# Edge-convolution kernel prologue: source-index and destination padding, the sortedness flag, and the order of the batch-norm statistics work across the engines

A Trainium2 kernel in raw Bass, reviewed for correctness before it was run.

## The reference

~~~python
import numpy as np
import jax
import jax.numpy as jnp
def _softmax(x, axis=-1):
    return jax.nn.softmax(x, axis=axis)
def _gelu(x):
    return jax.nn.gelu(x, approximate=True)
def _silu(x):
    return jax.nn.silu(x)
def _sigmoid(x):
    return jax.nn.sigmoid(x)
def _layernorm(x, axis=-1, eps=1e-05):
    m = jnp.mean(x, axis=axis, keepdims=True)
    v = jnp.var(x, axis=axis, keepdims=True)
    return (x - m) / jnp.sqrt(v + eps)
def _scatter_add(tgt, idx, src, axis=0):
    return tgt.at[idx].add(src)
def _segment_sum(src, seg, n):
    return jax.ops.segment_sum(src, seg, n)
kernel_name = 'mk_gnn_resnorm_d1_gnn_r8_6ab0a4'
def setup_inputs(seed: int=0):
    np.random.seed(seed)
    _w = jnp.asarray
    def _rec_inputs():
        import jax
        import jax.numpy as jnp
        _gk = jax.random.key(seed)
        x = -0.0005121 + 1.001 * jax.random.normal(jax.random.fold_in(_gk, 1), (6250, 64), jnp.float32)
        src = jax.random.randint(jax.random.fold_in(_gk, 2), (200000,), 0, 6250, jnp.int32)
        dst = jax.random.randint(jax.random.fold_in(_gk, 3), (200000,), 0, 6250, jnp.int32)
        _o = jnp.argsort(dst, stable=True)
        src = src[_o]
        dst = dst[_o]
        return (x, src, dst)
    x, src, dst = _rec_inputs()
    def _L0_gnn_setup():
        import jax, jax.numpy as jnp
        import numpy as np
        N_NODES = 6250
        N_EDGES = 100000
        IN_CH = 64
        HID = 128
        OUT_CH = 64
        BN_EPS = 1e-05
        key = jax.random.key(seed)
        k = jax.random.split(key, 6)
        x = jax.random.normal(k[0], (N_NODES, IN_CH), dtype=jnp.float32)
        edge_index = jax.random.randint(k[1], (2, N_EDGES), 0, N_NODES, dtype=jnp.int64)
        gamma = jnp.ones((IN_CH,), dtype=jnp.float32)
        beta = jnp.zeros((IN_CH,), dtype=jnp.float32)
        W1 = jax.random.normal(k[2], (2 * IN_CH, HID), dtype=jnp.float32) * 0.05
        b1 = jnp.zeros((HID,), dtype=jnp.float32)
        W2 = jax.random.normal(k[3], (HID, OUT_CH), dtype=jnp.float32) * 0.05
        b2 = jnp.zeros((OUT_CH,), dtype=jnp.float32)
        return {'x': x, 'edge_index': edge_index, 'gamma': gamma, 'beta': beta, 'W1': W1, 'b1': b1, 'W2': W2, 'b2': b2}
    _L0_gnn_all = _L0_gnn_setup()
    _L0_gnn_in = {k: v for k, v in _L0_gnn_all.items() if k in ('gamma', 'beta', 'W1', 'b1', 'W2', 'b2')}
    del _L0_gnn_all
    return {'x': x, 'src': src, 'dst': dst, 'L0_gnn_gamma': _L0_gnn_in['gamma'], 'L0_gnn_beta': _L0_gnn_in['beta'], 'L0_gnn_W1': _L0_gnn_in['W1'], 'L0_gnn_b1': _L0_gnn_in['b1'], 'L0_gnn_W2': _L0_gnn_in['W2'], 'L0_gnn_b2': _L0_gnn_in['b2']}
def reference(x, src, dst, L0_gnn_gamma, L0_gnn_beta, L0_gnn_W1, L0_gnn_b1, L0_gnn_W2, L0_gnn_b2):
    import jax
    import jax.numpy as jnp
    def _L0_gnn_ref(x, edge_index, gamma, beta, W1, b1, W2, b2):
        import jax, jax.numpy as jnp
        import numpy as np
        N_NODES = 6250
        N_EDGES = 100000
        IN_CH = 64
        HID = 128
        OUT_CH = 64
        BN_EPS = 1e-05
        mean = jnp.mean(x, axis=0)
        var = jnp.mean(jnp.square(x - mean), axis=0)
        xn = (x - mean) * jax.lax.rsqrt(var + BN_EPS) * gamma + beta
        src = edge_index[0]
        dst = edge_index[1]
        xi = xn[dst]
        xj = xn[src]
        feat = jnp.concatenate([xi, xj - xi], axis=-1)
        h = jax.nn.relu(feat @ W1 + b1)
        msg = h @ W2 + b2
        agg = jax.ops.segment_max(msg, dst, num_segments=N_NODES)
        agg = jnp.where(jnp.isfinite(agg), agg, 0.0)
        return jax.nn.relu(agg)
    edge_index = jnp.stack([src, dst])
    x = _layernorm(x + _L0_gnn_ref(x, edge_index, L0_gnn_gamma, L0_gnn_beta, L0_gnn_W1, L0_gnn_b1, L0_gnn_W2, L0_gnn_b2), axis=-1)
    return x
_drawn_inputs = setup_inputs
def setup_inputs(seed=0):
    import zlib
    import numpy as np
    out = dict(_drawn_inputs(seed))
    spreads = {'L0_gnn_gamma': (1.0, 0.2),
     'L0_gnn_beta': (0.0, 0.504),
     'L0_gnn_b1': (0.0, 0.1),
     'L0_gnn_b2': (0.0, 0.1)}
    factors = {}
    for name, (base, spread) in spreads.items():
        noise = np.random.default_rng([zlib.crc32(name.encode()), seed]).standard_normal(out[name].shape)
        drawn = base * np.exp(spread * noise) if base else spread * noise
        out[name] = jnp.asarray(drawn.astype(out[name].dtype))
    for name, factor in factors.items():
        out[name] = (out[name] * factor).astype(out[name].dtype)
    return out
~~~

## The kernel before

This version passed the check below.

~~~python
import concourse.bass as bass
import concourse.mybir as mybir
import numpy as np
from contextlib import ExitStack
def edge_conv_program(nc, x, src, dst, gamma, beta, W1, b1, W2, b2, out):
    f32, i32, bf16 = mybir.dt.float32, mybir.dt.int32, mybir.dt.bfloat16
    ALU, ACT, AX = mybir.AluOpType, mybir.ActivationFunctionType, mybir.AxisListType
    P = 128
    N, C = x.shape
    E = src.shape[0]
    HID = W1.shape[1]
    TG = 4
    GE = TG * P
    SG = 7
    ST = SG * TG
    SE = SG * GE
    NSB = -(-E // (2 * SE)) * 2
    ITERS, IG = NSB // 2, 2 * SG
    EP = NSB * SE
    PAD = EP - E
    TILES = EP // P
    GT0, GT = PAD // P, -(-E // P)
    TB = -(-TILES // P)
    PART = PAD % P
    FIRST = -(-PAD // P)
    SKIP = [t for t in range(PAD // P) if t % TG < TG - 1]
    PN = max(p for p in range(1, P + 1) if N % p == 0)
    TN = N // PN
    C1 = C + 1
    SMID = (NSB - 2) // 16 * 16
    SCALE = -(2.0 ** 112)
    EPS = 1e-5
    CREDIT_DMA = 16
    AT_ACC, AT_CENTRE, AT_STD, AT_NORM = [SG + 1, IG + 1], [SG + 3, IG + 1], [SG + 3, IG + 1], [SG + 4, IG + 1]
    GATHER_CUTS = [(0, SG // 3), (SG // 3, 2 * SG // 3), (2 * SG // 3, SG)]
    ROWS0 = [16 * (TG - sum(t // TG == k for t in SKIP)) for k in range(IG)]
    ND = 6
    KT = GE // NSB
    assert N >= P and PAD + 1 < SE and TILES > P >= 2 * ST and -(-ST // KT) <= 4
    keys_dram = nc.dram_tensor("keys_dram", [NSB, SE + 1], bf16, kind="Internal").ap()
    dst_dram = nc.dram_tensor("dst_dram", [EP], i32, kind="Internal").ap()
    ctx = ExitStack()
    with ctx:
        def sb(name, shape, dt=f32):
            return ctx.enter_context(nc.sbuf_tensor(name, shape, dt))
        def pb(name, shape, dt=f32):
            return ctx.enter_context(nc.psum_tensor(name, shape, dt))
        def sem(name):
            return ctx.enter_context(nc.semaphore(name))
        ident = sb("ident", [P, P])
        ones = sb("ones", [P, P])
        eps_col = sb("eps_col", [P, 1])
        slot_col = sb("slot_col", [P, 1])
        slot_row = sb("slot_row", [P, P])
        src_t = sb("src_t", [P, TB, P], i32)
        src_f = sb("src_f", [P, TB, P])
        src_ix = sb("src_ix", [P, TB * P], i32)
        dst_r = sb("dst_r", [NSB, SE + 2], i32)
        win_col = sb("win_col", [NSB, 1])
        keys = sb("keys", [NSB, SE + 1], bf16)
        step = sb("step", [NSB, SE + 1], bf16)
        last_r = sb("last_r", [NSB, SE])
        last_key = sb("last_key", [P, ST, NSB])
        first_dst = sb("first_dst", [1, NSB + 1], i32)
        win0 = sb("win0", [1, NSB + 1], i32)
        win_step = sb("win_step", [1, NSB])
        moved = sb("moved", [1, NSB])
        carry_col = sb("carry_col", [P, NSB])
        slot_key = sb("slot_key", [P, 1])
        slot_keys = sb("slot_keys", [P, P])
        order_col = sb("order_col", [NSB, 1])
        order = sb("order", [1, 4])
        in_order = sb("in_order", [1, 1], i32)
        xn = sb("xn", [P, TN, C])
        xc = sb("xc", [P, TN, C])
        part = sb("part", [P, C])
        part_sq = sb("part_sq", [P, C])
        mean_b = sb("mean_b", [P, C])
        w_raw = sb("w_raw", [P, HID])
        w_a = sb("w_a", [P, HID])
        w_cat = sb("w_cat", [P, HID])
        w2 = sb("w2", [HID, C])
        b1c = sb("b1c", [HID, 1])
        bias1 = sb("bias1", [HID, 1])
        b2b = sb("b2b", [P, C])
        gam = sb("gam", [P, 1])
        bet = sb("bet", [P, 1])
        bn = sb("bn", [P, 6])
        ix = [sb(f"ix{u}", [P, ST], i32) for u in range(2)]
        xs = sb("xs", [P, IG, TG, C])
        KB0 = 16
        kb = [sb(f"kb{u}", [P, KB0 + SE], bf16) for u in range(2)]
        xwin = [sb(f"xwin{u}", [P, C]) for u in range(2)]
        xw = [sb(f"xw{u}", [P, 3, C], bf16) for u in range(2)]
        xw_rest = sb("xw_rest", [P, C])
        onehot = sb("onehot", [P, 2, GE], bf16)
        reset = sb("reset", [C, SG, GE], bf16)
        feat = sb("feat", [P, 2, GE])
        hid = sb("hid", [HID, 2, GE])
        runmax = sb("runmax", [C, 2, GE])
        rows = sb("rows", [P, 2, TG, C1])
        pick = sb("pick", [P, 2, TG, P])
        shift = sb("shift", [P, P])
        acc = sb("acc", [P, C1])
        res = sb("res", [P, C])
        cen = sb("cen", [P, C])
        cen_sq = sb("cen_sq", [P, C])
        norm = sb("norm", [P, 5])
        y = sb("y", [P, C])
        best = sb("best", [C1, 1 + N])
        pair_dst = sb("pair_dst", [P, 1], i32)
        pair_ix = sb("pair_ix", [P, 2], i32)
        pair = sb("pair", [P, 2, C])
        dst_row = sb("dst_row", [1, P], i32)
        col_row = sb("col_row", [1, P], i32)
        msg = sb("msg", [C1, P])
        ps_feat = pb("ps_feat", [P, 2, GE])
        ps_hid = pb("ps_hid", [HID, 2, GE])
        ps_msg = pb("ps_msg", [P, 2, GE])
        ps_rows = pb("ps_rows", [P, GE])
        ps_acc = pb("ps_acc", [P, GE])
        ps_src = [ps_feat[:, 0, 0:P], ps_feat[:, 1, 0:P], ps_hid[:, 0, 0:P], ps_hid[:, 1, 0:P]]
        ps_last = [ps_feat[:, 0, :], ps_feat[:, 1, :], ps_hid[:, 0, :], ps_hid[:, 1, :]]
        ps_order = ps_msg[0:1, 0, 0:NSB]
        ps_sum = ps_msg[:, 1, 0:C]
        ps_var = ps_rows[:, 0:2]
        ps_moved = ps_acc[:, 0:NSB]
        ps_bias = ps_acc[:, 0:1]
        LAST_CUTS = [(b, b * KT, min(ST, (b + 1) * KT)) for b in range(-(-ST // KT))]
        consts_ready = sem("consts_ready")
        ones_ready = sem("ones_ready")
        skip_ready = sem("skip_ready")
        src_pad_ready, pads_ready = sem("src_pad_ready"), sem("pads_ready")
        src_first, src_in = sem("src_first"), sem("src_in")
        dst_in, x_in, win_in, par_in = sem("dst_in"), sem("x_in"), sem("win_in"), sem("par_in")
        keys_out = sem("keys_out")
        src_f_ready, src_ps, src_ix_ready = sem("src_f_ready"), sem("src_ps"), sem("src_ix_ready")
        keys_ready = sem("keys_ready")
        last_r_ready, last_ps, last_ready = sem("last_r_ready"), sem("last_ps"), sem("last_ready")
        g_dst_out, g_dst_in, g_ix, g_pair_in = sem("g_dst_out"), sem("g_dst_in"), sem("g_ix"), sem("g_pair_in")
        g_feat_ps, g_feat, g_hid_ps, g_hid = sem("g_feat_ps"), sem("g_feat"), sem("g_hid_ps"), sem("g_hid")
        g_msg_ps, g_msg, g_merged = sem("g_msg_ps"), sem("g_msg"), sem("g_merged")
        g_block, g_col = sem("g_block"), sem("g_col")
        order_ready, order_ps, flag_ready = sem("order_ready"), sem("order_ps"), sem("flag_ready")
        part_ready, sum_ps, xc_ready, sq_ready, var_ps = sem("part_ready"), sem("sum_ps"), sem("xc_ready"), sem("sq_ready"), sem("var_ps")
        std_in, std_ready = sem("std_in"), sem("std_ready")
        fold_ready, bias_ps, weights_ready = sem("fold_ready"), sem("bias_ps"), sem("weights_ready")
        slot_keys_ready = sem("slot_keys_ready")
        dve_step = sem("dve_step")
        ix_first = sem("ix_first")
        ix_in = [sem(f"ix_in{u}") for u in range(2)]
        rows_in = [sem(f"rows_in{k}") for k in range(IG)]
        key_in = [sem(f"key_in{u}") for u in range(2)]
        xwin_in = [sem(f"xwin_in{u}") for u in range(2)]
        split_step = sem("split_step")
        onehot_ready, reset_ready = sem("onehot_ready"), sem("reset_ready")
        feat_ps, feat_sb = sem("feat_ps"), sem("feat_sb")
        hid_ps, hid_sb = sem("hid_ps"), sem("hid_sb")
        msg_ps, run_ready = sem("msg_ps"), sem("run_ready")
        rows_ps, rows_sb, pick_ready = sem("rows_ps"), sem("rows_sb"), sem("pick_ready")
        moved_ready, moved_ps, carry_ready, shift_ready = sem("moved_ready"), sem("moved_ps"), sem("carry_ready"), sem("shift_ready")
        acc_ps, acc_sb = sem("acc_ps"), sem("acc_sb")
        end_step, end_sq, end_std, y_ready, y_out = sem("end_step"), sem("end_sq"), sem("end_std"), sem("y_ready"), sem("y_out")
        block = ctx.enter_context(nc.Block())
        def overlapped(ap, start, rows_, width, stride):
            return bass.AP(tensor=ap.tensor, offset=start, ap=[[stride, rows_], [1, width]])
        def node_blocks(eng, body):
            with eng.Fori(0, N // P) as b:
                body(b, b * P)
            if N % P:
                body(N // P, N - P)
        @block.sync
        def _(sp):
            def edge(tile):
                return tile * P - PAD
            sp.wait_ge(src_pad_ready, 2)
            sp.dma_start(src_t[FIRST:P, 0, :], src[edge(FIRST):edge(P)].rearrange("(t i) -> t i", i=P)).then_inc(src_first, 16)
            if PART:
                sp.dma_start(src_t[FIRST - 1:FIRST, 0, PART:P], src[0:P - PART].rearrange("(t i) -> t i", t=1)).then_inc(src_first, 16)
            whole = TILES // P
            if whole > 1:
                sp.dma_start(src_t[:, 1:whole, :],
                             src[edge(P):edge(whole * P)].rearrange("(b t i) -> t b i", t=P, i=P)).then_inc(src_in, 16)
            if TILES % P:
                sp.dma_start(src_t[0:TILES % P, whole, :], src[edge(whole * P):E].rearrange("(t i) -> t i", i=P)).then_inc(src_in, 16)
            sp.wait_ge(pads_ready, 2)
            sp.dma_start(dst_r[0:1, 1 + PAD:SE + 2], overlapped(dst, 0, 1, SE + 1 - PAD, SE)).then_inc(dst_in, 16)
            if SMID:
                sp.dma_start(dst_r[1:1 + SMID, :], overlapped(dst, SE - PAD - 1, SMID, SE + 2, SE)).then_inc(dst_in, 16)
            sp.dma_start(dst_r[1 + SMID:NSB - 1, :],
                         overlapped(dst, (1 + SMID) * SE - PAD - 1, NSB - 2 - SMID, SE + 2, SE)).then_inc(dst_in, 16)
            sp.dma_start(dst_r[NSB - 1:NSB, 0:SE + 1], overlapped(dst, E - SE - 1, 1, SE + 1, SE)).then_inc(dst_in, 16)
            sp.dma_start(xn[0:PN, :, :], x.rearrange("(p t) c -> p t c", t=TN)).then_inc(x_in, 16)
            sp.wait_ge(keys_ready, 1)
            sp.dma_start(keys_dram, keys[:, :]).then_inc(keys_out, 16)
            sp.wait_ge(keys_out, 16)
            sp.wait_ge(src_ix_ready, TB)
            sp.wait_ge(flag_ready, 1)
            windowed = sp.value_load(in_order[0:1, 0:1], min_val=0, max_val=1)
            def load_keys(s, u):
                sp.dma_start(kb[u][:, KB0 - 1:KB0 + SE],
                             keys_dram[bass.ds(s, 1), :].to_broadcast([P, SE + 1])).then_inc(key_in[u], 16)
            def load_window(s, u):
                first = sp.value_load(win0[0:1, bass.ds(s, 1)], min_val=0, max_val=N - P)
                sp.dma_start(xwin[u][:, :], x[bass.ds(first, P), :]).then_inc(xwin_in[u], 16)
            def store_window(s):
                first = sp.value_load(win0[0:1, bass.ds(s, 1)], min_val=0, max_val=N - P)
                sp.wait_ge(y_ready, s + 1)
                sp.dma_start(out[bass.ds(first, P), :], y[:, :]).then_inc(y_out, 16)
            with sp.If(windowed == 1):
                for u in range(2):
                    load_keys(u, u)
                    load_window(u, u)
                with sp.Fori(0, ITERS - 1) as it:
                    for u in range(2):
                        arrived = {n: sp.to_reg(it * (16 * TG) + n) for n in sorted(set(ROWS0[u * SG:(u + 1) * SG]))}
                        for g in range(SG):
                            sp.wait_ge(rows_in[u * SG + g], arrived[ROWS0[u * SG + g]])
                        sp.dma_start(ix[u][:, :], src_ix[:, bass.ds(it * (2 * ST) + (2 + u) * ST, ST)]).then_inc(ix_in[u], 16)
                        sp.wait_ge(reset_ready, it * IG + SG * (u + 1))
                        load_keys(it * 2 + (2 + u), u)
                        sp.wait_ge(end_step, it * (2 * ND) + (ND * (u + 1) + 2))
                        load_window(it * 2 + (2 + u), u)
                        store_window(it * 2 + u)
                for u in range(2):
                    store_window(NSB - 2 + u)
                sp.wait_ge(y_out, CREDIT_DMA + 16 * NSB)
            with sp.Else():
                sp.dma_start(dst_dram.rearrange("(s e) -> s e", e=SE), dst_r[:, 1:SE + 1]).then_inc(g_dst_out, 16)
                def node_block(b, first):
                    sp.wait_ge(end_step, b * ND + 2)
                    sp.dma_start(xwin[0][:, :], x[bass.ds(first, P), :]).then_inc(xwin_in[0], 16)
                    sp.wait_ge(y_ready, b + 1)
                    sp.dma_start(out[bass.ds(first, P), :], y[:, :]).then_inc(y_out, 16)
                node_blocks(sp, node_block)
                sp.wait_ge(y_out, CREDIT_DMA + 16 * -(-N // P))
        @block.gpsimd
        def _(pool):
            pool.memset(src_t[0:max(FIRST, 1), 0, :], 0).then_inc(src_pad_ready, 1)
            pool.memset(src_t[:, TB - 1, :], 0).then_inc(src_pad_ready, 1)
            pool.memset(ident[:, :], 0.0).then_inc(consts_ready, 1)
            pool.wait_ge(consts_ready, 1)
            pool.affine_select(out=ident[:, :], in_=ident[:, :], compare_op=ALU.not_equal, fill=1.0, base=0,
                               pattern=[[-1, P]], channel_multiplier=1).then_inc(consts_ready, 1)
            pool.iota(slot_col[:, :], pattern=[[0, 1]], base=1, channel_multiplier=1,
                      allow_small_or_imprecise_dtypes=True).then_inc(consts_ready, 1)
            pool.iota(slot_row[:, :], pattern=[[1, P]], base=1, channel_multiplier=0,
                      allow_small_or_imprecise_dtypes=True).then_inc(consts_ready, 1)
            def gather(it):
                later = not isinstance(it, int)
                for u in range(2):
                    for g0, g1 in GATHER_CUTS:
                        used = u * SG + g1
                        if later:
                            used = pool.to_reg(it * IG + used)
                            copied = pool.to_reg(it * 16)
                        pool.wait_ge(ix_first, 2)
                        pool.wait_ge(feat_ps, used)
                        if later:
                            pool.wait_ge(ix_in[u], copied)
                        for g in range(g0, g1):
                            for t in range(TG):
                                col = g * TG + t
                                if not later and u * ST + col in SKIP:
                                    continue
                                pool.indirect_dma_start(xs[:, u * SG + g, t, :], None, x[:, :],
                                                        bass.IndirectOffsetOnAxis(ap=ix[u][:, col:col + 1], axis=0))\
                                    .then_inc(rows_in[u * SG + g], 16)
            gather(0)
            pool.wait_ge(flag_ready, 1)
            windowed = pool.value_load(in_order[0:1, 0:1], min_val=0, max_val=1)
            with pool.If(windowed == 1):
                with pool.Fori(1, ITERS) as it:
                    gather(it)
            with pool.Else():
                with pool.Fori(0, GT) as i:
                    pool.wait_ge(g_dst_in, i * 32 + 32)
                    pool.wait_ge(g_merged, i * P + 1)
                    pool.tensor_copy(pair_ix[:, 0:1], src_ix[:, bass.ds(i + GT0, 1)]).then_inc(g_ix, 16)
                    pool.tensor_scalar(pair_ix[:, 1:2], pair_dst[:, :], 0.0, 0.0, ALU.add, ALU.max).then_inc(g_ix, 16)
                    pool.wait_ge(src_ix_ready, TB)
                    pool.wait_ge(g_ix, i * 32 + 32)
                    for side in range(2):
                        pool.indirect_dma_start(pair[:, side, :], None, x[:, :],
                                                bass.IndirectOffsetOnAxis(ap=pair_ix[:, side:side + 1], axis=0)).then_inc(g_pair_in, 16)
        @block.scalar
        def _(act):
            def take_acc(s):
                act.wait_ge(acc_ps, s * SG + SG)
                act.wait_ge(end_step, s * ND + 1)
                act.activation(acc[:, :], ps_acc[:, 0:C1], ACT.Copy).then_inc(acc_sb, 1)
            def deviation(s):
                act.wait_ge(end_step, s * ND + (ND + 5))
                act.activation(cen_sq[:, :], cen[:, :], ACT.Square, accum_out=norm[:, 2:3]).then_inc(end_sq, 1)
                act.wait_ge(end_sq, s + 1)
                act.activation(norm[:, 3:4], norm[:, 2:3], ACT.Sqrt, bias=eps_col[:, :], scale=1.0 / C).then_inc(end_std, 1)
            act.wait_ge(pads_ready, 3)
            act.dma_start(first_dst[:, 1:NSB], bass.AP(tensor=dst.tensor, offset=SE - PAD, ap=[[0, 1], [SE, NSB - 1], [1, 1]]),
                          allow_slow_non_contiguous=True).then_inc(win_in, 16)
            for h in range(2):
                act.dma_start(w_raw[h * C:(h + 1) * C, :], W1[C:2 * C, :]).then_inc(par_in, 16)
                act.dma_start(gam[h * C:(h + 1) * C, :], gamma.rearrange("(c a) -> c a", a=1)).then_inc(par_in, 16)
                act.dma_start(bet[h * C:(h + 1) * C, :], beta.rearrange("(c a) -> c a", a=1)).then_inc(par_in, 16)
            act.dma_start(w_a[C:2 * C, :], W1[0:C, :]).then_inc(par_in, 16)
            act.dma_start(w2[:, :], W2).then_inc(par_in, 16)
            act.dma_start(b1c[:, :], b1.rearrange("(c a) -> c a", a=1)).then_inc(par_in, 16)
            act.dma_start(b2b[:, :], b2.rearrange("(a c) -> a c", a=1).to_broadcast([P, C])).then_inc(par_in, 16)
            act.sem_inc(acc_sb, 1)
            act.sem_inc(end_step, ND)
            act.sem_inc(y_out, CREDIT_DMA)
            act.wait_ge(xc_ready, 1)
            act.activation(xc[0:PN, :, :], xc[0:PN, :, :], ACT.Square).then_inc(sq_ready, 1)
            for b, t0, t1 in LAST_CUTS:
                act.wait_ge(last_ps, b + 1)
                act.activation(last_key[:, t0:t1, :], ps_last[b][:, 0:(t1 - t0) * NSB].rearrange("p (t s) -> p t s", s=NSB),
                               ACT.Copy).then_inc(last_ready, 1)
            act.wait_ge(std_in, 1)
            act.activation(bn[:, 2:3], bn[:, 1:2], ACT.Sqrt).then_inc(std_ready, 1)
            act.wait_ge(weights_ready, 1)
            act.wait_ge(src_ix_ready, TB)
            act.wait_ge(ones_ready, 4)
            act.wait_ge(flag_ready, 1)
            windowed = act.value_load(in_order[0:1, 0:1], min_val=0, max_val=1)
            with act.If(windowed == 1):
                with act.Fori(0, ITERS) as it:
                    base = it * IG
                    for k in range(IG + 2):
                        if k < IG:
                            act.wait_ge(feat_ps, base + (IG + k + 1))
                            if k >= 2:
                                act.wait_ge(hid_ps, base + (k - 1))
                            act.activation(feat[:, k % 2, :], ps_feat[:, k % 2, :], ACT.Copy).then_inc(feat_sb, 1)
                        j = k - 2
                        if 0 <= j < IG:
                            act.wait_ge(rows_ps, base + (j + 1))
                            if j >= 2:
                                act.wait_ge(acc_ps, base + (j - 1))
                            act.activation(rows[:, j % 2, :, 0:C], ps_rows[:, 0:TG * C].rearrange("p (t c) -> p t c", c=C),
                                           ACT.Copy).then_inc(rows_sb, 1)
                        if k < IG:
                            act.wait_ge(hid_ps, base + (k + 1))
                            if k >= 2:
                                act.wait_ge(msg_ps, base + (k - 1))
                            act.activation(hid[:, k % 2, :], ps_hid[:, k % 2, :], ACT.Relu,
                                           bias=bias1[:, :]).then_inc(hid_sb, 1)
                        if k in AT_ACC:
                            take_acc(it * 2 + AT_ACC.index(k))
                        if k in AT_STD:
                            deviation(it * 2 + AT_STD.index(k))
            with act.Else():
                act.wait_ge(g_dst_out, 16)
                with act.Fori(0, GT) as i:
                    act.wait_ge(g_merged, i * P + 1)
                    act.dma_start(pair_dst[:, :], dst_dram[bass.ds(i * P + GT0 * P, P)].rearrange("(p a) -> p a", a=1)).then_inc(g_dst_in, 16)
                    act.dma_start(dst_row[:, :], dst_dram[bass.ds(i * P + GT0 * P, P)].rearrange("(a e) -> a e", a=1)).then_inc(g_dst_in, 16)
                    act.wait_ge(g_feat_ps, i + 1)
                    act.activation(feat[:, 0, 0:P], ps_feat[:, 0, 0:P], ACT.Copy).then_inc(g_feat, 1)
                    act.wait_ge(g_hid_ps, i + 1)
                    act.activation(hid[:, 0, 0:P], ps_hid[:, 0, 0:P], ACT.Relu, bias=bias1[:, :]).then_inc(g_hid, 1)
                def node_block(b, first):
                    take_acc(b)
                    deviation(b)
                node_blocks(act, node_block)
        @block.vector
        def _(dve):
            done = [0]
            def chain(ins):
                done[0] += 1
                ins.then_inc(dve_step, 1)
                dve.wait_ge(dve_step, done[0])
            def centre(s, u, loads):
                n0 = s * ND + ND
                dve.wait_ge(acc_sb, s + 2)
                dve.scalar_tensor_tensor(res[:, :], b2b[:, :], acc[:, C:C1], acc[:, 0:C], ALU.mult, ALU.add).then_inc(end_step, 1)
                dve.wait_ge(xwin_in[u], loads * 16)
                dve.wait_ge(end_step, n0 + 1)
                dve.scalar_tensor_tensor(res[:, :], res[:, :], 0.0, xwin[u][:, :], ALU.max, ALU.add).then_inc(end_step, 1)
                dve.wait_ge(end_step, n0 + 2)
                dve.tensor_reduce(norm[:, 0:1], res[:, :], AX.X, ALU.add).then_inc(end_step, 1)
                dve.wait_ge(end_step, n0 + 3)
                dve.tensor_scalar(norm[:, 1:2], norm[:, 0:1], 1.0 / C, None, ALU.mult).then_inc(end_step, 1)
                dve.wait_ge(end_step, n0 + 4)
                dve.tensor_scalar(cen[:, :], res[:, :], norm[:, 1:2], None, ALU.subtract).then_inc(end_step, 1)
            def normalise(s):
                dve.wait_ge(end_std, s + 1)
                dve.reciprocal(norm[:, 4:5], norm[:, 3:4]).then_inc(end_step, 1)
                dve.wait_ge(y_out, s * 16 + CREDIT_DMA)
                dve.wait_ge(end_step, s * ND + 2 * ND)
                dve.tensor_scalar(y[:, :], cen[:, :], norm[:, 4:5], None, ALU.mult).then_inc(y_ready, 1)
            dve.wait_ge(src_first, 32 if PART else 16)
            dve.tensor_copy(src_f[:, 0, :], src_t[:, 0, :]).then_inc(src_f_ready, 1)
            dve.wait_ge(src_ps, 1)
            for u in range(2):
                dve.tensor_copy(ix[u][:, :], ps_src[0][:, u * ST:(u + 1) * ST]).then_inc(ix_first, 1)
            chain(dve.memset(dst_r[:, :], N))
            dve.memset(dst_r[0:1, 0:1 + PAD], -1).then_inc(pads_ready, 2)
            dve.memset(first_dst[:, :], N - 1).then_inc(pads_ready, 1)
            dve.memset(runmax[:, 1, GE - 1:GE], SCALE)
            dve.memset(ones[:, :], 1.0).then_inc(ones_ready, 1)
            dve.memset(rows[:, :, :, C:C1], 1.0).then_inc(ones_ready, 1)
            dve.memset(eps_col[:, :], EPS).then_inc(ones_ready, 1)
            for t in SKIP:
                dve.memset(xs[:, t // TG, t % TG, :], 0.0).then_inc(skip_ready, 1)
            dve.memset(acc[:, :], 0.0).then_inc(ones_ready, 1)
            dve.sem_inc(g_merged, 1)
            dve.tensor_copy(src_ix[:, 0:P], ps_src[0]).then_inc(src_ix_ready, 1)
            dve.wait_ge(src_in, 16 * ((TILES // P > 1) + (TILES % P > 0)))
            dve.tensor_copy(src_f[:, 1:TB, :], src_t[:, 1:TB, :]).then_inc(src_f_ready, 1)
            for b in range(1, TB):
                dve.wait_ge(src_ps, b + 1)
                dve.tensor_copy(src_ix[:, b * P:(b + 1) * P], ps_src[b % 4]).then_inc(src_ix_ready, 1)
            dve.wait_ge(dst_in, 64 if SMID else 48)
            chain(dve.tensor_scalar(win_col[:, :], dst_r[:, 1:2], float(N - P), -1.0, ALU.min, ALU.add))
            chain(dve.memset(win_col[0:1, :], -1.0))
            dve.tensor_scalar(keys[:, :], dst_r[:, 0:SE + 1], win_col[:, :], SCALE, ALU.subtract, ALU.mult).then_inc(keys_ready, 1)
            chain(dve.tensor_tensor(step[:, :], dst_r[:, 1:SE + 2], dst_r[:, 0:SE + 1], ALU.subtract))
            dve.tensor_reduce(order_col[:, :], step[:, :], AX.X, ALU.min).then_inc(order_ready, 1)
            dve.wait_ge(win_in, 16)
            chain(dve.tensor_scalar(win0[:, :], first_dst[:, :], float(N - P), None, ALU.min))
            chain(dve.memset(win0[:, 0:1], 0))
            dve.memset(moved[:, 0:1], 0.0).then_inc(moved_ready, 1)
            dve.tensor_tensor(moved[:, 1:NSB], win0[:, 1:NSB], win0[:, 0:NSB - 1], ALU.subtract).then_inc(moved_ready, 1)
            chain(dve.tensor_tensor(win_step[:, :], first_dst[:, 1:NSB + 1], win0[:, 0:NSB], ALU.subtract))
            chain(dve.tensor_reduce(order[:, 0:1], win_step[:, :], AX.X, ALU.max))
            chain(dve.tensor_scalar(order[:, 1:2], order[:, 0:1], -1.0, float(P - 1), ALU.mult, ALU.add))
            dve.wait_ge(order_ps, 1)
            chain(dve.tensor_reduce(order[:, 2:3], ps_order, AX.X, ALU.min))
            chain(dve.tensor_tensor(order[:, 3:4], order[:, 1:2], order[:, 2:3], ALU.min))
            dve.tensor_scalar(in_order[:, :], order[:, 3:4], 0.0, None, ALU.is_ge).then_inc(flag_ready, 1)
            dve.wait_ge(consts_ready, 4)
            dve.tensor_scalar(slot_key[:, :], slot_col[:, :], SCALE, None, ALU.mult).then_inc(slot_keys_ready, 1)
            dve.tensor_scalar(slot_keys[:, :], slot_row[:, :], SCALE, None, ALU.mult).then_inc(slot_keys_ready, 1)
            dve.wait_ge(moved_ps, 1)
            dve.tensor_scalar(carry_col[:, :], ps_moved, -1.0, slot_col[:, :], ALU.mult, ALU.add).then_inc(carry_ready, 1)
            dve.wait_ge(x_in, 16)
            dve.tensor_reduce(part[0:PN, :], xn[0:PN, :, :].rearrange("p t c -> p c t"), AX.X, ALU.add).then_inc(part_ready, 1)
            dve.wait_ge(sum_ps, 1)
            chain(dve.tensor_scalar(mean_b[:, :], ps_sum, 1.0 / N, None, ALU.mult))
            dve.tensor_tensor(xc[0:PN, :, :], xn[0:PN, :, :],
                              mean_b[0:PN, :].rearrange("p (a c) -> p a c", a=1).to_broadcast([PN, TN, C]),
                              ALU.subtract).then_inc(xc_ready, 1)
            dve.scalar_tensor_tensor(last_r[:, :], step[:, 1:SE + 1], 0.0, keys[:, 1:SE + 1], ALU.is_gt, ALU.mult).then_inc(last_r_ready, 1)
            dve.wait_ge(sq_ready, 1)
            dve.tensor_reduce(part_sq[0:PN, :], xc[0:PN, :, :].rearrange("p t c -> p c t"), AX.X, ALU.add).then_inc(part_ready, 1)
            dve.wait_ge(var_ps, 1)
            dve.tensor_scalar(bn[:, 1:2], ps_var[:, 0:1], 1.0 / N, EPS, ALU.mult, ALU.add).then_inc(std_in, 1)
            chain(dve.tensor_scalar(bn[:, 0:1], ps_var[:, 1:2], 1.0 / N, None, ALU.mult))
            dve.wait_ge(std_ready, 1)
            dve.wait_ge(par_in, 160)
            chain(dve.reciprocal(bn[:, 3:4], bn[:, 2:3]))
            chain(dve.tensor_tensor(bn[:, 4:5], bn[:, 3:4], gam[:, :], ALU.mult))
            chain(dve.tensor_tensor(bn[:, 3:4], bn[:, 0:1], bn[:, 4:5], ALU.mult))
            chain(dve.tensor_tensor(bn[:, 5:6], bet[:, :], bn[:, 3:4], ALU.subtract))
            chain(dve.tensor_tensor(w_raw[C:2 * C, :], w_a[C:2 * C, :], w_raw[C:2 * C, :], ALU.subtract))
            dve.tensor_scalar(w_cat[:, :], w_raw[:, :], bn[:, 4:5], None, ALU.mult).then_inc(fold_ready, 1)
            dve.wait_ge(bias_ps, 1)
            dve.tensor_tensor(bias1[:, :], ps_bias, b1c[:, :], ALU.add).then_inc(weights_ready, 1)
            dve.wait_ge(slot_keys_ready, 2)
            dve.wait_ge(carry_ready, 1)
            dve.wait_ge(last_ready, len(LAST_CUTS))
            dve.wait_ge(flag_ready, 1)
            windowed = dve.value_load(in_order[0:1, 0:1], min_val=0, max_val=1)
            with dve.If(windowed == 1):
                with dve.Fori(0, ITERS) as it:
                    base = it * IG
                    for k in range(IG + 2):
                        if k < IG:
                            u, g = divmod(k, SG)
                            e0 = KB0 + g * GE
                            if g == 0:
                                n0 = u * 4
                                dve.wait_ge(xwin_in[u], it * 16 + 16)
                                dve.tensor_copy(xw[u][:, 0, :], xwin[u][:, :]).then_inc(split_step, 1)
                                dve.wait_ge(split_step, it * 8 + (n0 + 1))
                                dve.tensor_tensor(xw_rest[:, :], xwin[u][:, :], xw[u][:, 0, :], ALU.subtract).then_inc(split_step, 1)
                                dve.wait_ge(split_step, it * 8 + (n0 + 2))
                                dve.tensor_copy(xw[u][:, 1, :], xw_rest[:, :]).then_inc(split_step, 1)
                                dve.wait_ge(split_step, it * 8 + (n0 + 3))
                                dve.tensor_tensor(xw[u][:, 2, :], xw_rest[:, :], xw[u][:, 1, :], ALU.subtract).then_inc(split_step, 1)
                                dve.wait_ge(key_in[u], it * 16 + 16)
                            if k >= 2:
                                dve.wait_ge(feat_ps, base + (IG + k - 1))
                            dve.tensor_scalar(onehot[:, k % 2, :], kb[u][:, e0:e0 + GE], slot_key[:, :], None,
                                              ALU.is_equal).then_inc(onehot_ready, 1)
                            dve.tensor_tensor(reset[:, g, :], kb[u][0:C, e0:e0 + GE], kb[u][0:C, e0 - 1:e0 - 1 + GE],
                                              ALU.subtract).then_inc(reset_ready, 1)
                        j = k - 2
                        if 0 <= j < IG:
                            u, g = divmod(j, SG)
                            if j >= 2:
                                dve.wait_ge(acc_ps, base + (j - 1))
                            if g == 0:
                                dve.tensor_tensor(shift[:, :], slot_row[:, :], carry_col[:, bass.ds(it * 2 + u, 1)].to_broadcast([P, P]),
                                                  ALU.is_equal).then_inc(shift_ready, 1)
                            dve.tensor_tensor(pick[:, j % 2, :, :],
                                              slot_keys[:, :].rearrange("p (a n) -> p a n", a=1).to_broadcast([P, TG, P]),
                                              last_key[:, g * TG:(g + 1) * TG, bass.ds(it * 2 + u, 1)].to_broadcast([P, TG, P]),
                                              ALU.is_equal).then_inc(pick_ready, 1)
                            dve.wait_ge(msg_ps, base + (j + 1))
                            dve.wait_ge(reset_ready, base + (j + 1))
                            if j >= 2:
                                dve.wait_ge(rows_ps, base + (j - 1))
                            if j > 0:
                                dve.wait_ge(run_ready, base + j)
                            dve.tensor_tensor_scan(runmax[:, j % 2, :], reset[:, j % SG, :], ps_msg[0:C, j % 2, :],
                                                   runmax[:, (j + 1) % 2, GE - 1:GE], ALU.add, ALU.max).then_inc(run_ready, 1)
                        if k in AT_CENTRE:
                            u = AT_CENTRE.index(k)
                            centre(it * 2 + u, u, it + 1)
                        if k in AT_NORM:
                            normalise(it * 2 + AT_NORM.index(k))
            with dve.Else():
                dve.memset(best[0:C, :], SCALE).then_inc(g_msg, 1)
                dve.memset(best[C:C1, :], 0.0).then_inc(g_msg, 1)
                dve.memset(msg[C:C1, :], 1.0).then_inc(g_msg, 1)
                with dve.Fori(0, GT) as i:
                    dve.wait_ge(g_dst_in, i * 32 + 32)
                    dve.tensor_scalar(col_row[:, :], dst_row[:, :], 1.0, None, ALU.add).then_inc(g_col, 1)
                    dve.wait_ge(g_msg_ps, i + 1)
                    dve.wait_ge(g_col, i + 1)
                    dve.tensor_copy(msg[0:C, :], ps_msg[0:C, 0, 0:P]).then_inc(g_msg, 1)
                    with dve.Fori(0, P) as e:
                        node = dve.value_load(col_row[0:1, bass.ds(e, 1)], min_val=0, max_val=N)
                        dve.wait_ge(g_msg, i + 4)
                        dve.wait_ge(g_merged, i * P + e + 1)
                        dve.tensor_tensor(best[:, bass.ds(node, 1)], best[:, bass.ds(node, 1)], msg[:, bass.ds(e, 1)],
                                          ALU.max).then_inc(g_merged, 1)
                def node_block(b, first):
                    dve.wait_ge(g_merged, GT * P + 1)
                    dve.tensor_copy(msg[:, :], best[:, bass.ds(first + 1, P)]).then_inc(g_block, 1)
                    centre(b, 0, b + 1)
                    normalise(b)
                node_blocks(dve, node_block)
        @block.tensor
        def _(pe):
            pe.sem_inc(feat_ps, IG)
            pe.wait_ge(consts_ready, 4)
            for b in range(TB):
                pe.wait_ge(src_f_ready, 1 if b == 0 else 2)
                if b >= 4:
                    pe.wait_ge(src_ix_ready, b - 3)
                pe.transpose(ps_src[b % 4], src_f[:, b, :], ident[:, :]).then_inc(src_ps, 1)
            pe.wait_ge(order_ready, 1)
            pe.transpose(ps_order, order_col[:, :], ident[0:NSB, 0:NSB]).then_inc(order_ps, 1)
            pe.wait_ge(ones_ready, 1)
            pe.wait_ge(moved_ready, 2)
            pe.matmul(ps_moved, ones[0:1, :], moved[:, :], start=True, stop=True).then_inc(moved_ps, 1)
            pe.wait_ge(part_ready, 1)
            pe.matmul(ps_sum, ones[0:PN, :], part[0:PN, :], start=True, stop=True).then_inc(sum_ps, 1)
            pe.wait_ge(src_ix_ready, TB)
            pe.wait_ge(last_r_ready, 1)
            for b, t0, t1 in LAST_CUTS:
                for t in range(t0, t1):
                    last = pe.transpose(ps_last[b][:, (t - t0) * NSB:(t - t0 + 1) * NSB], last_r[:, t * P:(t + 1) * P],
                                        ident[0:NSB, 0:NSB])
                last.then_inc(last_ps, 1)
            pe.wait_ge(part_ready, 2)
            for col, of in ((0, part_sq), (1, part)):
                for h in range(2):
                    last = pe.matmul(ps_var[h * C:(h + 1) * C, col:col + 1], of[0:PN, :], ones[0:PN, 0:1], start=True, stop=True)
            last.then_inc(var_ps, 1)
            pe.wait_ge(carry_ready, 1)
            pe.wait_ge(fold_ready, 1)
            pe.matmul(ps_bias, w_raw[:, :], bn[:, 5:6], start=True, stop=True).then_inc(bias_ps, 1)
            pe.wait_ge(weights_ready, 1)
            pe.wait_ge(last_ready, len(LAST_CUTS))
            if SKIP:
                pe.wait_ge(skip_ready, len(SKIP))
            pe.wait_ge(flag_ready, 1)
            windowed = pe.value_load(in_order[0:1, 0:1], min_val=0, max_val=1)
            with pe.If(windowed == 1):
                with pe.Fori(0, ITERS) as it:
                    base = it * IG
                    for k in range(IG + 2):
                        if k < IG:
                            u, g = divmod(k, SG)
                            if k >= 2:
                                pe.wait_ge(feat_sb, base + (k - 1))
                            pe.wait_ge(rows_in[k], it * (16 * TG) + ROWS0[k])
                            if g == 0:
                                pe.wait_ge(split_step, it * 8 + 4 * (u + 1))
                            pe.wait_ge(onehot_ready, base + (k + 1))
                            for w in range(3):
                                pe.matmul(ps_feat[C:2 * C, k % 2, :], xw[u][:, w, :], onehot[:, k % 2, :], start=(w == 0), stop=(w == 2))
                            for t in range(TG):
                                last = pe.transpose(ps_feat[0:C, k % 2, t * P:(t + 1) * P], xs[:, k, t, :], ident[:, :])
                            last.then_inc(feat_ps, 1)
                        j = k - 2
                        if 0 <= j < IG:
                            pe.wait_ge(consts_ready, 4)
                            pe.wait_ge(run_ready, base + (j + 1))
                            for t in range(TG):
                                last = pe.transpose(ps_rows[:, t * C:(t + 1) * C], runmax[:, j % 2, t * P:(t + 1) * P], ident[0:C, 0:C])
                            last.then_inc(rows_ps, 1)
                        j = k - 1
                        if 0 <= j < IG:
                            pe.wait_ge(hid_sb, base + (j + 1))
                            if j >= 2:
                                pe.wait_ge(run_ready, base + (j - 1))
                            pe.matmul(ps_msg[0:C, j % 2, :], w2[:, :], hid[:, j % 2, :], start=True, stop=True).then_inc(msg_ps, 1)
                        if k < IG:
                            pe.wait_ge(feat_sb, base + (k + 1))
                            if k >= 2:
                                pe.wait_ge(hid_sb, base + (k - 1))
                            pe.matmul(ps_hid[:, k % 2, :], w_cat[:, :], feat[:, k % 2, :], start=True, stop=True).then_inc(hid_ps, 1)
                        j = k - 2
                        if 0 <= j < IG:
                            u, g = divmod(j, SG)
                            pe.wait_ge(rows_sb, base + (j + 1))
                            pe.wait_ge(pick_ready, base + (j + 1))
                            if g == 0:
                                pe.wait_ge(acc_sb, it * 2 + (u + 1))
                                pe.wait_ge(shift_ready, it * 2 + (u + 1))
                                pe.matmul(ps_acc[:, 0:C1], shift[:, :], acc[:, :], start=True, stop=False)
                            for t in range(TG):
                                last = pe.matmul(ps_acc[:, 0:C1], pick[:, j % 2, t, :], rows[:, j % 2, t, :],
                                                 start=False, stop=(g == SG - 1 and t == TG - 1))
                            last.then_inc(acc_ps, 1)
            with pe.Else():
                with pe.Fori(0, GT) as i:
                    pe.wait_ge(g_pair_in, i * 32 + 32)
                    pe.transpose(ps_feat[:, 0, 0:P], pair[:, :, :].rearrange("p s c -> p (s c)"), ident[:, :]).then_inc(g_feat_ps, 1)
                    pe.wait_ge(g_feat, i + 1)
                    pe.matmul(ps_hid[:, 0, 0:P], w_cat[:, :], feat[:, 0, 0:P], start=True, stop=True).then_inc(g_hid_ps, 1)
                    pe.wait_ge(g_hid, i + 1)
                    pe.matmul(ps_msg[0:C, 0, 0:P], w2[:, :], hid[:, 0, 0:P], start=True, stop=True).then_inc(g_msg_ps, 1)
                def node_block(b, first):
                    pe.wait_ge(consts_ready, 4)
                    pe.wait_ge(acc_sb, b + 1)
                    pe.wait_ge(g_block, b + 1)
                    pe.transpose(ps_acc[:, 0:C1], msg[:, :], ident[0:C1, 0:C1]).then_inc(acc_ps, SG)
                node_blocks(pe, node_block)
_INS = ["x", "src", "dst", "L0_gnn_gamma", "L0_gnn_beta", "L0_gnn_W1", "L0_gnn_b1", "L0_gnn_W2", "L0_gnn_b2"]
def kernel(**inputs):
    import concourse.bacc as bacc
    from concourse.bass_utils import run_bass_kernel_spmd as run
    nc = bacc.Bacc("TRN2", target_bir_lowering=False, num_devices=1)
    arrays, args = {}, []
    for name in _INS:
        a = np.ascontiguousarray(inputs[name])
        arrays[f"in_{name}"] = a
        args.append(nc.dram_tensor(f"in_{name}", a.shape, mybir.dt.from_np(a.dtype), kind="ExternalInput").ap())
    out = nc.dram_tensor("out_0", inputs["x"].shape, mybir.dt.float32, kind="ExternalOutput").ap()
    edge_conv_program(nc, *args, out)
    r = run(nc, [arrays], core_ids=[0])
    return r.results[0]["out_0"]
~~~

## The change

The change shortens the prologue before the windowed loop. The first source-index load no longer waits for the padding memsets, and the full clear of `dst_r` shrinks to its last column, where row 55 has the one cell that no DMA fills. The test that `dst` is sorted moves off VectorE: ScalarE sums `relu(-step)` along each row through its accumulator output, and a one-column matmul adds the rows, so a zero total means sorted. The node-sum reduction, the mean and the centring of `x` are pulled forward into the time when VectorE would otherwise wait for that answer.

~~~diff
--- before.py
+++ after.py
@@ -67,8 +67,9 @@
         moved = sb("moved", [1, NSB])
         carry_col = sb("carry_col", [P, NSB])
         slot_key = sb("slot_key", [P, 1])
         slot_keys = sb("slot_keys", [P, P])
+        down = sb("down", [NSB, SE + 1], bf16)
         order_col = sb("order_col", [NSB, 1])
         order = sb("order", [1, 4])
         in_order = sb("in_order", [1, 1], i32)
         xn = sb("xn", [P, TN, C])
@@ -120,9 +121,9 @@
         ps_rows = pb("ps_rows", [P, GE])
         ps_acc = pb("ps_acc", [P, GE])
         ps_src = [ps_feat[:, 0, 0:P], ps_feat[:, 1, 0:P], ps_hid[:, 0, 0:P], ps_hid[:, 1, 0:P]]
         ps_last = [ps_feat[:, 0, :], ps_feat[:, 1, :], ps_hid[:, 0, :], ps_hid[:, 1, :]]
-        ps_order = ps_msg[0:1, 0, 0:NSB]
+        ps_order = ps_msg[0:1, 0, 0:1]
         ps_sum = ps_msg[:, 1, 0:C]
         ps_var = ps_rows[:, 0:2]
         ps_moved = ps_acc[:, 0:NSB]
         ps_bias = ps_acc[:, 0:1]
@@ -134,9 +135,9 @@
         src_first, src_in = sem("src_first"), sem("src_in")
         dst_in, x_in, win_in, par_in = sem("dst_in"), sem("x_in"), sem("win_in"), sem("par_in")
         keys_out = sem("keys_out")
         src_f_ready, src_ps, src_ix_ready = sem("src_f_ready"), sem("src_ps"), sem("src_ix_ready")
-        keys_ready = sem("keys_ready")
+        keys_ready, step_ready = sem("keys_ready"), sem("step_ready")
         last_r_ready, last_ps, last_ready = sem("last_r_ready"), sem("last_ps"), sem("last_ready")
         g_dst_out, g_dst_in, g_ix, g_pair_in = sem("g_dst_out"), sem("g_dst_in"), sem("g_ix"), sem("g_pair_in")
         g_feat_ps, g_feat, g_hid_ps, g_hid = sem("g_feat_ps"), sem("g_feat"), sem("g_hid_ps"), sem("g_hid")
         g_msg_ps, g_msg, g_merged = sem("g_msg_ps"), sem("g_msg"), sem("g_merged")
@@ -172,10 +173,10 @@
         @block.sync
         def _(sp):
             def edge(tile):
                 return tile * P - PAD
-            sp.wait_ge(src_pad_ready, 2)
             sp.dma_start(src_t[FIRST:P, 0, :], src[edge(FIRST):edge(P)].rearrange("(t i) -> t i", i=P)).then_inc(src_first, 16)
+            sp.wait_ge(src_pad_ready, 1 + (FIRST > 0))
             if PART:
                 sp.dma_start(src_t[FIRST - 1:FIRST, 0, PART:P], src[0:P - PART].rearrange("(t i) -> t i", t=1)).then_inc(src_first, 16)
             whole = TILES // P
             if whole > 1:
@@ -235,9 +236,10 @@
                 node_blocks(sp, node_block)
                 sp.wait_ge(y_out, CREDIT_DMA + 16 * -(-N // P))
         @block.gpsimd
         def _(pool):
-            pool.memset(src_t[0:max(FIRST, 1), 0, :], 0).then_inc(src_pad_ready, 1)
+            if FIRST:
+                pool.memset(src_t[0:FIRST, 0, :], 0).then_inc(src_pad_ready, 1)
             pool.memset(src_t[:, TB - 1, :], 0).then_inc(src_pad_ready, 1)
             pool.memset(ident[:, :], 0.0).then_inc(consts_ready, 1)
             pool.wait_ge(consts_ready, 1)
             pool.affine_select(out=ident[:, :], in_=ident[:, :], compare_op=ALU.not_equal, fill=1.0, base=0,
@@ -307,8 +309,10 @@
             act.dma_start(b2b[:, :], b2.rearrange("(a c) -> a c", a=1).to_broadcast([P, C])).then_inc(par_in, 16)
             act.sem_inc(acc_sb, 1)
             act.sem_inc(end_step, ND)
             act.sem_inc(y_out, CREDIT_DMA)
+            act.wait_ge(step_ready, 1)
+            act.activation(down[:, :], step[:, :], ACT.Relu, scale=-1.0, accum_out=order_col[:, :]).then_inc(order_ready, 1)
             act.wait_ge(xc_ready, 1)
             act.activation(xc[0:PN, :, :], xc[0:PN, :, :], ACT.Square).then_inc(sq_ready, 1)
             for b, t0, t1 in LAST_CUTS:
                 act.wait_ge(last_ps, b + 1)
@@ -387,14 +391,15 @@
                 dve.wait_ge(y_out, s * 16 + CREDIT_DMA)
                 dve.wait_ge(end_step, s * ND + 2 * ND)
                 dve.tensor_scalar(y[:, :], cen[:, :], norm[:, 4:5], None, ALU.mult).then_inc(y_ready, 1)
             dve.wait_ge(src_first, 32 if PART else 16)
+            dve.wait_ge(src_pad_ready, 1 + (FIRST > 0))
             dve.tensor_copy(src_f[:, 0, :], src_t[:, 0, :]).then_inc(src_f_ready, 1)
             dve.wait_ge(src_ps, 1)
             for u in range(2):
                 dve.tensor_copy(ix[u][:, :], ps_src[0][:, u * ST:(u + 1) * ST]).then_inc(ix_first, 1)
-            chain(dve.memset(dst_r[:, :], N))
-            dve.memset(dst_r[0:1, 0:1 + PAD], -1).then_inc(pads_ready, 2)
+            dve.memset(dst_r[:, SE + 1:SE + 2], N).then_inc(pads_ready, 1)
+            dve.memset(dst_r[0:1, 0:1 + PAD], -1).then_inc(pads_ready, 1)
             dve.memset(first_dst[:, :], N - 1).then_inc(pads_ready, 1)
             dve.memset(runmax[:, 1, GE - 1:GE], SCALE)
             dve.memset(ones[:, :], 1.0).then_inc(ones_ready, 1)
             dve.memset(rows[:, :, :, C:C1], 1.0).then_inc(ones_ready, 1)
@@ -412,34 +417,35 @@
             dve.wait_ge(dst_in, 64 if SMID else 48)
             chain(dve.tensor_scalar(win_col[:, :], dst_r[:, 1:2], float(N - P), -1.0, ALU.min, ALU.add))
             chain(dve.memset(win_col[0:1, :], -1.0))
             dve.tensor_scalar(keys[:, :], dst_r[:, 0:SE + 1], win_col[:, :], SCALE, ALU.subtract, ALU.mult).then_inc(keys_ready, 1)
-            chain(dve.tensor_tensor(step[:, :], dst_r[:, 1:SE + 2], dst_r[:, 0:SE + 1], ALU.subtract))
-            dve.tensor_reduce(order_col[:, :], step[:, :], AX.X, ALU.min).then_inc(order_ready, 1)
+            dve.tensor_tensor(step[:, :], dst_r[:, 1:SE + 2], dst_r[:, 0:SE + 1], ALU.subtract).then_inc(step_ready, 1)
+            dve.wait_ge(x_in, 16)
+            dve.tensor_reduce(part[0:PN, :], xn[0:PN, :, :].rearrange("p t c -> p c t"), AX.X, ALU.add).then_inc(part_ready, 1)
             dve.wait_ge(win_in, 16)
             chain(dve.tensor_scalar(win0[:, :], first_dst[:, :], float(N - P), None, ALU.min))
             chain(dve.memset(win0[:, 0:1], 0))
             dve.memset(moved[:, 0:1], 0.0).then_inc(moved_ready, 1)
             dve.tensor_tensor(moved[:, 1:NSB], win0[:, 1:NSB], win0[:, 0:NSB - 1], ALU.subtract).then_inc(moved_ready, 1)
             chain(dve.tensor_tensor(win_step[:, :], first_dst[:, 1:NSB + 1], win0[:, 0:NSB], ALU.subtract))
             chain(dve.tensor_reduce(order[:, 0:1], win_step[:, :], AX.X, ALU.max))
             chain(dve.tensor_scalar(order[:, 1:2], order[:, 0:1], -1.0, float(P - 1), ALU.mult, ALU.add))
+            dve.wait_ge(sum_ps, 1)
+            chain(dve.tensor_scalar(mean_b[:, :], ps_sum, 1.0 / N, None, ALU.mult))
+            dve.tensor_tensor(xc[0:PN, :, :], xn[0:PN, :, :],
+                              mean_b[0:PN, :].rearrange("p (a c) -> p a c", a=1).to_broadcast([PN, TN, C]),
+                              ALU.subtract).then_inc(xc_ready, 1)
             dve.wait_ge(order_ps, 1)
-            chain(dve.tensor_reduce(order[:, 2:3], ps_order, AX.X, ALU.min))
+            chain(dve.tensor_scalar(order[:, 2:3], ps_order, -1.0, None, ALU.mult))
             chain(dve.tensor_tensor(order[:, 3:4], order[:, 1:2], order[:, 2:3], ALU.min))
             dve.tensor_scalar(in_order[:, :], order[:, 3:4], 0.0, None, ALU.is_ge).then_inc(flag_ready, 1)
             dve.wait_ge(consts_ready, 4)
             dve.tensor_scalar(slot_key[:, :], slot_col[:, :], SCALE, None, ALU.mult).then_inc(slot_keys_ready, 1)
             dve.tensor_scalar(slot_keys[:, :], slot_row[:, :], SCALE, None, ALU.mult).then_inc(slot_keys_ready, 1)
             dve.wait_ge(moved_ps, 1)
             dve.tensor_scalar(carry_col[:, :], ps_moved, -1.0, slot_col[:, :], ALU.mult, ALU.add).then_inc(carry_ready, 1)
-            dve.wait_ge(x_in, 16)
-            dve.tensor_reduce(part[0:PN, :], xn[0:PN, :, :].rearrange("p t c -> p c t"), AX.X, ALU.add).then_inc(part_ready, 1)
-            dve.wait_ge(sum_ps, 1)
-            chain(dve.tensor_scalar(mean_b[:, :], ps_sum, 1.0 / N, None, ALU.mult))
-            dve.tensor_tensor(xc[0:PN, :, :], xn[0:PN, :, :],
-                              mean_b[0:PN, :].rearrange("p (a c) -> p a c", a=1).to_broadcast([PN, TN, C]),
-                              ALU.subtract).then_inc(xc_ready, 1)
+            dve.wait_ge(step_ready, 1)
+            dve.wait_ge(keys_ready, 1)
             dve.scalar_tensor_tensor(last_r[:, :], step[:, 1:SE + 1], 0.0, keys[:, 1:SE + 1], ALU.is_gt, ALU.mult).then_inc(last_r_ready, 1)
             dve.wait_ge(sq_ready, 1)
             dve.tensor_reduce(part_sq[0:PN, :], xc[0:PN, :, :].rearrange("p t c -> p c t"), AX.X, ALU.add).then_inc(part_ready, 1)
             dve.wait_ge(var_ps, 1)
@@ -539,15 +545,15 @@
                 pe.wait_ge(src_f_ready, 1 if b == 0 else 2)
                 if b >= 4:
                     pe.wait_ge(src_ix_ready, b - 3)
                 pe.transpose(ps_src[b % 4], src_f[:, b, :], ident[:, :]).then_inc(src_ps, 1)
+            pe.wait_ge(ones_ready, 1)
+            pe.wait_ge(part_ready, 1)
+            pe.matmul(ps_sum, ones[0:PN, :], part[0:PN, :], start=True, stop=True).then_inc(sum_ps, 1)
             pe.wait_ge(order_ready, 1)
-            pe.transpose(ps_order, order_col[:, :], ident[0:NSB, 0:NSB]).then_inc(order_ps, 1)
-            pe.wait_ge(ones_ready, 1)
+            pe.matmul(ps_order, order_col[:, :], ones[0:NSB, 0:1], start=True, stop=True).then_inc(order_ps, 1)
             pe.wait_ge(moved_ready, 2)
             pe.matmul(ps_moved, ones[0:1, :], moved[:, :], start=True, stop=True).then_inc(moved_ps, 1)
-            pe.wait_ge(part_ready, 1)
-            pe.matmul(ps_sum, ones[0:PN, :], part[0:PN, :], start=True, stop=True).then_inc(sum_ps, 1)
             pe.wait_ge(src_ix_ready, TB)
             pe.wait_ge(last_r_ready, 1)
             for b, t0, t1 in LAST_CUTS:
                 for t in range(t0, t1):
~~~

## The check

The check is the build for the chip, then a run in the instruction-level simulator with its race detector on. The run must end, and the outputs must be finite and agree with the reference within bounds. The ways it can end:

A. it passes
B. a data race: two accesses to the same memory (SBUF, PSUM or DRAM) that nothing orders, a PSUM bank conflict among them
C. a semaphore race: a wait that different increments can meet, or an increment or clear that is not ordered with a wait and can change what the wait sees
D. deadlock or hang: instructions wait on each other for ever, whether the build finds the cycle, the simulator stops, or the run times out
E. NaN or inf turns up in an output or on the way
F. wrong values: finite, but they differ from the reference by more than the check allows
G. a read of memory that was never written or still holds another tile's data, or an access out of bounds
H. the build refuses the kernel: no space, an operand or instruction that the hardware rules do not allow, or a check of the builder such as low-precision accumulation
I. the chip stops the program with an error

## The review, before the run

The shapes give PAD=704, FIRST=6, PART=64, TB=13, NSB=56, SE=3584, SMID=48, PN=125 and TN=50.

**Source loads.** The early DMA writes `src_t[FIRST:P, 0, :]`, rows 6 to 127 of block 0. The Pool memsets write rows 0 to 5 of block 0 and all of block 12, so they are disjoint from it. The half-row DMA (row 5, columns 64 to 127) and the block-12 DMA follow `sp.wait_ge(src_pad_ready, 1 + (FIRST > 0))`, which is 2 for two increments. Before `src_f[:, 0, :]`, VectorE used to learn of the memsets only through SP. It now has its own `dve.wait_ge(src_pad_ready, ...)` before `src_f[:, 0, :]`, and this also covers block 12. `src_first` still reaches 32.

**dst_r coverage.** With the full memset gone, every cell needs another writer.
- Row 0: the memset writes columns 0 to 704 and the DMA writes 705 to 3585.
- Rows 1 to 48 and 49 to 54: the DMAs write all 3586 columns.
- Row 55: the DMA writes 0 to 3584, and column 3585 is N from `dst_r[:, SE + 1:SE + 2]`.

No cell is left unwritten. The two memsets do not overlap, because 705 is below 3585, so dropping the `chain` between them is safe. `pads_ready` is raised 1+1+1 by one in-order engine. SP's wait for 2 covers both `dst_r` memsets before overlapping DMAs, and ACT's wait for 3 covers `first_dst`. VectorE sees these writes again through `dst_in` at 64, from four DMAs. `chain` counts itself, so removing links leaves its waits consistent.

**step, keys and last_r.** `step` is no longer chained. ACT waits `step_ready` 1. VectorE adds waits on `step_ready` and `keys_ready` before `last_r`. ACT and VectorE only read `step` afterwards. `down` has one writer and no reader.

**Sortedness flag.** `order_col` is fp32 and takes the ACT accumulator. `deviation` already reuses an accumulator output without clearing it, so the output overwrites. The matmul has K=56, M=1, N=1, both operands start at partition 0, and `ones` is covered by `ones_ready` 1. A nonzero integer difference keeps its sign in bf16, and the summands are non-negative, so the total is zero exactly when no step is negative. Negation may give -0.0, and `is_ge 0.0` still holds. The pad edge gives dst[0]+1 and the tail gives N-dst[-1], both positive.

**Deadlock.**
- VectorE reaches `step` without anything later on ACT. ACT has issued its parameter DMAs and `sem_inc`s before waiting.
- `part` needs only `x_in`, and SP issues that load before its `keys_ready` wait.
- PE runs sum, order, moved. VectorE produces `part` and `moved` before waiting for `sum_ps`, and ACT produces `order_col` independently.
- VectorE issues `xc_ready` before waiting for `order_ps`. ACT performs the order activation before its `xc_ready` wait.
- PE finishes `ps_moved` before waiting for `last_r_ready`, so `carry_col` is not stuck.

**PSUM.** `ps_sum` is in bank 1 of `ps_msg`, `ps_order` in bank 0, and `ps_moved` in `ps_acc`. A VectorE read of `ps_sum` may overlap the order matmul, but in a different bank. VectorE reads one element of `ps_order`, the one written. Later writers of these banks wait for `flag_ready` or `carry_ready`.

**Space.** `down` adds 7170 bytes per partition. The total is about 195,200 bytes plus alignment. The Trainium skill's SBUF page gives about 208 KiB usable on trn2, which is 212,992 bytes, so it fits. Semaphores rise by one to about 92.

**Least trust.** The ACT accumulator instruction is the newest form, with bf16 in and out, an fp32 accumulator, an immediate `scale=-1.0` and a default bias. Each ingredient has a close relative in the passing version. The odd-sized `down` allocation is a smaller build risk, since an fp32 tensor follows it.

Chances: A 90%, B 3%, C 1%, D 1%, E 0.5%, F 1.5%, G 1%, H 1.5%, I 0.5%.

Forecast: A.

## The result

The version passed the check.

## Which parts matter

Each of these was run through the same check:

- the change without its part at lines 239 to 311 (from `pool.memset(src_t[0:max(FIRST, 1), 0, :], 0).then_inc(src_pad_ready, 1`) of the kernel before: deadlocked ("DeadlockException: Deadlock detected! / simulate(): machine quiescent with 25 timeline(s) still parked — deadlock: /   core 0 I-1163: parked on SemWait { wait: SyncWait { sync_type: semaphore, id: 134, ant_name: Some("order_ps"), wait_mode: sem_ge_imm, wait_value: Some(1), wait_reg: None }, receive_overhead_ns: 7 }")
- the change without its part at lines 391 to 396 (from `dve.tensor_copy(src_f[:, 0, :], src_t[:, 0, :]).then_inc(src_f_ready, `) of the kernel before: passed the check
- the change without its part at lines 435 to 549 (from `dve.wait_ge(x_in, 16)`) of the kernel before: was refused by the build ("AssertionError: matmul output free dimension mismatch: expected 56 (rhs free dimension), but got 1 /   line 655, in kernel: edge_conv_program(nc, *args, out) /   line 545, in edge_conv_program: @block.tensor")

## Why

The change holds because each shortcut in the prologue keeps a wait, or another writer, for everything the removed code supplied.

**Sortedness flag.** `order_ready` now has one source, the ScalarE line `act.activation(down[:, :], step[:, :], ACT.Relu, scale=-1.0, accum_out=order_col[:, :])`. The wait just before it is for `step_ready`, which VectorE raises without needing anything later from ScalarE.

The run without the part at lines 239 to 311 decides that this line is needed. In code order, TensorE passes the `ps_sum` matmul and then stops at `pe.wait_ge(order_ready, 1)`, just before the matmul that raises `order_ps`. VectorE passes its `xc_ready` instruction and then stops at `dve.wait_ge(order_ps, 1)`, the wait in the printed message. VectorE waits for TensorE, and TensorE waits for an increment that no engine issues any more. This is a missing increment, not a cycle. The memset half of that part changes nothing here, since `max(FIRST, 1)` and `FIRST` are both 6.

The numbers stay right because every summand is non-negative. An integer step below zero stays below zero in bf16, so the total is zero exactly when no step is negative.

**Shape of `ps_order`.** The new slice is one column wide, so the TensorE instruction that writes it must change with it. The run without the part at lines 435 to 549 kept the old transpose of `order_col` against a 56-wide identity. The build refused it: "expected 56 (rhs free dimension), but got 1". That run stopped at build, so it says nothing about the new order on TensorE or the new waits before `last_r`.

**Clearing `dst_r`.** Row 0 gets columns 0 to 704 from a memset and 705 to 3585 from a DMA. Rows 1 to 54 are filled whole by DMAs. Row 55 gets columns 0 to 3584 from a DMA, and column 3585 from `dve.memset(dst_r[:, SE + 1:SE + 2], N)`. Without that memset, the last cell of row 55 would be read unwritten (not run). The two memsets raise `pads_ready` by one each, and SP waits for 2 before its overlapping DMAs.

With the part at lines 391 to 396 left out, the full clear returns and VectorE's own `src_pad_ready` wait goes, and the check still passed. The wait is spare for this shape. PART is 64, so VectorE needs `src_first` at 32, and the second load behind that count is issued only after SP's own pad wait. Where FIRST is positive and PART is 0, the wait would be the only direct order (not run).

**Early source load.** It writes rows 6 to 127 of block 0, while the memsets write rows 0 to 5 and block 12. With FIRST equal to 0, the old `max(FIRST, 1)` would clear row 0 beside the early load. `if FIRST:` removes that clash (not run).

**Order of the statistics.** VectorE raises `moved_ready` and `part_ready` before waiting for `sum_ps`, and `xc_ready` before waiting for `order_ps`. One slip would be enough for a deadlock: with the `part` reduction left behind the `order_ps` wait on VectorE, as in the kernel before, TensorE would wait for `part_ready` ahead of the order matmul. Another cycle would need two slips together: the sum matmul behind `order_ready` on TensorE, and the order activation behind `xc_ready` on ScalarE (neither was run).

**Reads of `step`.** `last_r` has explicit `step_ready` and `keys_ready` waits. Several chained VectorE instructions stand in between and probably order it already. Whether the waits are needed is not run.

**Not settled.** `dst` arrives sorted, so the flag's answer for unsorted edges is not run. The general path also computes the convolution, so a pass does not by itself show which branch ran.

## On a chip

The Trainium skill's page on ScalarE activation tables reports the accumulator matching its model on trn2 "for the functions tested" and says that bf16 operands and the accumulator output work the same whichever table is read. It does not name Relu among the tested functions, and no chip run is shown here, so this exact instruction is not measured on a chip. Whether the reordering saves time is also open, since nothing shown measures it.

## The review in hindsight

The forecast of A was right. Two steps decided it. The first counted `dst_r` cell by cell and found row 55, column 3585 covered by the narrow memset. The second walked each engine through the new order and noted that "ACT produces `order_col` independently". The run without the ScalarE line agrees with that walk, since with the line gone VectorE is found parked on `order_ps`.

There are two real gaps. The review wrote that VectorE "now has its own" pad wait, without saying that `src_first` at 32 already implies the memsets when PART is 64. A run without that wait passed. The code shows this: the second source load comes after SP's `src_pad_ready` wait, and VectorE needs both loads.

The review also proved the flag's arithmetic for both answers but did not say that the inputs are sorted by `argsort`, so only one answer is ever asked for.

The review put the least trust in the accumulator instruction. That was reasonable as the newest form in the change, and it passed.

## What to carry to other kernels

When a reduction moves to another engine, check that the semaphore it raised has exactly one new source and that the writer and every consumer of the resized result fit its new shape. The runs here ended in a deadlock when the new source was missing and in a build refusal when the writer of `ps_order` kept the old shape. When a full clear is narrowed, list the writer of every cell. When a wait is added, follow the existing waits first, since it may already be implied for the shape under test.
